# Multi-head graph attention followed by a graph convolution on dense adjacency

A Trainium2 kernel in raw Bass, and a series of changes to it. Each change is traced through the code, then its result is given.

The nodes are handled in `NT` = 16 tiles of 128 rows, in `NG` = 4 groups of `G` = 4; one `ps_adj` bank holds eight 128-column blocks, which is `NT // 2`. In the first phase the scalar engine normalises each tile, the tensor engine transposes it, and the vector engine's `copy_hT` places it in one of four slots of `hT`, a view of `work`. The tensor engine then forms `seq`, transposes the adjacency tile, and once per group uses PSUM bank 6 to compute the attention scores, which reach `s12`, `st_grp` and `st_rows`. Later phases build step masks per head, accumulate the attention sums in PSUM, apply the output projection, and run two adjacency products. Every order between engines comes from counting semaphores, some of which are primed by `start_rings` or `sem_inc` so that the first trips pass.

## The inputs

The reference program's inputs, by name, type and shape:

~~~text
x: float32 [2048, 512]
adj: float32 [2048, 2048]
L0_gnn_W_seq: float32 [512, 512]
L0_gnn_a1: float32 [32]
L0_gnn_a2: float32 [32]
L0_gnn_W_out: float32 [512, 512]
L0_gnn_b_out: float32 [512]
~~~

## The kernel

This version passes the check below. Parts that the changes do not touch are left out, as marked.

~~~python
from contextlib import ExitStack
import concourse.bass as bass
from concourse import mybir
P = 128
F32 = mybir.dt.float32
BF16 = mybir.dt.bfloat16
F16 = mybir.dt.float16
FP8 = mybir.dt.float8e4
U32 = mybir.dt.uint32
U8 = mybir.dt.uint8
ALU = mybir.AluOpType
ACT = mybir.ActivationFunctionType
AX_X = mybir.AxisListType.X
ds = bass.ds
class Semaphores:
    def __init__(self, sem):
        self.settled = sem("settled")
        self.w_in = sem("w_in")
        self.a_in = sem("a_in")
        self.x_first = sem("x_first")
        self.x_rest = sem("x_rest")
        self.adj_in0 = sem("adj_in0")
# ... lines 23 to 118 left out
def gat_gcn(nc, x, adj, w_seq, a1, a2, w_out, b_out, out):
    N, D = x.shape
    DH = a1.shape[0]
    H = D // DH
    NT = N // P
    KC = D // P
    G = 4
    NG = NT // G
    HALF = N // 2
    TU = NT // 2
    CJ = 4
    NCH = NT // CJ
    NPART = 3
    W33 = DH + 1
    SLOT = H * W33
    ALPHA = 0.2
    EPS = 1e-5
    BIG = 2.0 ** 90
    TINY = 2.0 ** -50
    G_SCALE = 2.0 ** 10
    Z_SCALE = 2.0 ** 5
    LO_SCALE = 2.0 ** 11
    ONE8 = 0x38
    DVE_JT = ((3, 11), (3, 11))
    DVE_PER_HEAD = len(DVE_JT[0]) + len(DVE_JT[1])
    s1_dram = nc.dram_tensor("s1_rows", [H, N], F32, kind="Internal").ap()
    with ExitStack() as ctx:
        def sb(name, shape, dt):
            return ctx.enter_context(nc.sbuf_tensor(name, shape, dt))
        def sem(name):
            return ctx.enter_context(nc.semaphore(name))
        adj_t = sb("adj_t", [P, NT, N], FP8)
        adj_n = sb("adj_n", [P, NT, N], FP8)
        nodes = sb("nodes", [P, NT, SLOT], F32)
        wmat = sb("wmat", [P, KC, D], F32)
        masks = sb("masks", [P, 32768], FP8)
        small_bufs = sb("small_bufs", [P, 3 * N], BF16)
        rows = sb("rows", [P, 2, HALF], F32)
        work = sb("work", [P, 8192], F32)
        ident = sb("ident", [P, P], F32)
        ident_b = sb("ident_b", [P, P], BF16)
        ones_b = sb("ones_b", [P, P], BF16)
        zeros_b = sb("zeros_b", [P, NT], BF16)
        ones_p = sb("ones_p", [P, P], F32)
        ones_f = sb("ones_f", [2 * H, P], F32)
        a12 = sb("a12", [P, 2, DH], F32)
        w12 = sb("w12", [P, KC, 2 * H], F32)
        stats = sb("stats", [P, G, 6], F32)
        mv = sb("mv", [P, G, 2], F32)
        std = sb("std", [P, G], F32)
        rstd = sb("rstd", [P, NT], F32)
        nmr = sb("nmr", [P, NT], F32)
        rowsum = sb("rowsum", [P, NT], F32)
        empty = sb("empty", [P, NT], F32)
        colsum = sb("colsum", [P, NT], F32)
        dinv = sb("dinv", [P, NT], F32)
        dsum = sb("dsum", [P, NT], F32)
        st_grp = sb("st_grp", [2 * H, G * P], F32)
        s_grp = sb("s_grp", [P, G, 2 * H], F32)
        s12 = sb("s12", [P, NT, 2 * H], F32)
        gmax = sb("gmax", [2 * H, NG], F32)
        smax = sb("smax", [2 * H, 1], F32)
        dmax = sb("dmax", [2 * H, 2 * H], F32)
        cmax = sb("cmax", [P, H], F32)
        tdiff = sb("tdiff", [P, NT, H], F32)
        tsum = sb("tsum", [P, NT, H], F32)
        tmin = sb("tmin", [P, NT, H], F32)
        v2 = sb("v2", [P, NT, 2, H], F32)
        u2 = sb("u2", [P, NT, 2, H], F32)
        n_empty = sb("n_empty", [P, 1], F32)
        kall = sb("kall", [P, NT, H], F32)
        nall = sb("nall", [P, NT, H], F32)
        s2cmp = sb("s2cmp", [P, NT, H], F32)
        kbias = sb("kbias", [P, 2, NT], F32)
        negs2 = sb("negs2", [P, 2, NT], F32)
        rden = sb("rden", [P, 2, TU], F32)
        x_slot = nodes[:, :, 0:D]
        seq = nodes[:, :, :].rearrange("p t (h c) -> p t h c", c=W33)
        stage = masks[:, :].bitcast(F32)
        adj_in = stage[:, 0:2 * N].rearrange("p (b n) -> p b n", b=2)
        adj_b = stage[:, 2 * N:3 * N].bitcast(BF16).rearrange("p (b n) -> p b n", b=2)
        h_buf = stage[:, 3 * N:3 * N + 2 * D].rearrange("p (b n) -> p b n", b=2)
        adj_t8 = adj_t[:, :, :].bitcast(U8)
# ... lines 202 to 204 left out
        g_parts = masks[:, :].bitcast(F16).rearrange("p (t s n) -> p t s n", s=2, n=D)
        wa_tmp = small_bufs[:, 0:2 * KC * D].bitcast(F32).rearrange("p (k h d) -> p k h d", k=KC, d=DH)
        s_buf = small_bufs[:, 0:2 * N].rearrange("p (b t i) -> p b t i", b=2, t=NT)
        a_buf = small_bufs[:, 0:N].bitcast(FP8).rearrange("p (b t i) -> p b t i", b=2, t=NT)
        z_tmp = small_bufs[:, 2 * N:2 * N + 4 * D].bitcast(F32).rearrange("p (b n) -> p b n", b=2)
        o_tmp = small_bufs[:, N:N + 4 * D].bitcast(F32).rearrange("p (b n) -> p b n", b=2)
        st_rows = rows[0:2 * H, :, :].rearrange("p b n -> p (b n)")
        hT = work[:, 0:KC * G * P].rearrange("p (k n) -> p k n", k=KC)
        VALS = NPART * NT * 2 * W33
        parts = work[:, 0:2 * VALS].rearrange("p (b q t s c) -> p b q t s c", b=2, q=NPART, t=NT, s=2)
# ... lines 215 to 219 left out
        def pair(n):
            return work[:, 2 * D * n:2 * D * n + 2 * D].rearrange("p (b n) -> p b n", b=2)
# ... lines 222 to 227 left out
        ps = ctx.enter_context(nc.psum_tensor("ps", [P, 8, 512], F32))
        ps_adj = [ps[:, 4 + b, :].bitcast(BF16).rearrange("p (t i) -> p t i", i=P) for b in range(2)]
        acc = [ps[:, 4 * b:4 * b + 4, :].rearrange("p b (t c) -> p (b t) c", t=2) for b in range(2)]
        s = Semaphores(sem)
        def x_loads(t, b):
            return 8 * (t - b) + 16
        def settle(eng):
            eng.sem_inc(s.settled, 1)
        def start_rings(eng, *names):
            for name in names:
                eng.sem_inc(name, 2)
        block = ctx.enter_context(nc.Block())
        @block.sync
        def _(sp):
# ... lines 242 to 249 left out
            sp.dma_start(adj_in[:, 1, :], adj_tiles[1]).then_inc(s.adj_in1, 16)
            for g in range(2, NG):
                sp.dma_start(x_slot[:, g * G:(g + 1) * G, :], x_t[g]).then_inc(s.x_rest, 16)
            with sp.Fori(0, NT // 2 - 1) as i:
# ... lines 254 to 256 left out
                sp.dma_start(adj_in[:, 1, :], adj_tiles[ds(2 * i + 3, 1)].rearrange("a p n -> (a p) n")).then_inc(s.adj_in1, 16)
            sp.wait_ge(s.rows_sb, NG)
            sp.wait_ge(s.small, 1)
            sp.dma_start(s1_dram, st_rows[0:H, :]).then_inc(s.rows_out, 16)
            sp.wait_ge(s.rows_out, 16)
            sp.dma_start(rows[:, 0, :], s1_dram[0:1, 0:HALF].partition_broadcast(P)).then_inc(s.row_in0, 16)
            sp.dma_start(rows[:, 1, :], s1_dram[0:1, HALF:N].partition_broadcast(P)).then_inc(s.row_in1, 16)
            sp.wait_ge(s.seq_ps, NT)
            sp.dma_start(wmat[:, :, :], w_out.rearrange("(k p) n -> p k n", p=P)).then_inc(s.wo_in, 16)
            with sp.Fori(0, H - 1) as h:
# ... lines 267 to 292 left out
        def _(pool):
            nc.gpsimd.memset(ident[:, :], 0.0).then_inc(s.consts0, 1)
            nc.gpsimd.memset(ones_b[:, :], 1.0).then_inc(s.consts, 1)
            nc.gpsimd.memset(ones_f[:, :], 1.0).then_inc(s.consts, 1)
# ... lines 297 to 301 left out
            pool.wait_ge(s.consts, 5)
            nc.gpsimd.tensor_copy(ident_b[:, :], ident[:, :]).then_inc(s.consts, 1)
            pool.wait_ge(s.w_in, 16)
            pool.wait_ge(s.a_in, 32)
            for n in range(2):
                if n:
                    pool.wait_ge(s.wa_red, n)
                nc.gpsimd.tensor_tensor(wa_tmp, wmat[:, :, :].rearrange("p k (h d) -> p k h d", d=DH),
                                        a12[:, n, :].unsqueeze(1).unsqueeze(1).broadcast_to([P, KC, H, DH]),
# ... lines 311 to 333 left out
            def add_x(t, b):
                pool.wait_ge(s.q_ready, t + 1)
                pool.wait_ge(s.xr_in0 if b == 0 else s.xr_in1, x_loads(t, b))
                settle(pool)
                nc.gpsimd.tensor_tensor(x_slot[:, ds(t, 1), :].rearrange("p a n -> p (a n)"), nbuf[:, b, :],
                                        xr[:, b, :], ALU.add).then_inc(s.x1_ready, 1)
            def low_part(t, b):
                pool.wait_ge(s.ghi, t + 1)
                settle(pool)
                nc.gpsimd.tensor_tensor(g_parts[:, ds(t, 1), 1, :].rearrange("p a n -> p (a n)"), xb[:, b, :],
                                        g_parts[:, ds(t, 1), 0, :].rearrange("p a n -> p (a n)"), ALU.subtract)\
                    .then_inc(s.glo, 1)
# ... lines 346 to 354 left out
        def _(act):
            def sqrt_var(g):
                act.wait_ge(s.var_ready, g + 1)
                nc.scalar.activation(std[:, :], mv[:, :, 1], ACT.Sqrt).then_inc(s.std_ready, 1)
            def relu_tile(t, b):
                nc.scalar.activation(h_buf[:, b, :], x_slot[:, ds(t, 1), :].rearrange("p a n -> p (a n)"), ACT.Relu,
                                     bias=nmr[:, ds(t, 1)], scale=rstd[:, ds(t, 1)]).then_inc(s.h_ready, 1)
            def cast_adj(t, b):
                act.wait_ge(s.adj_in0 if b == 0 else s.adj_in1, x_loads(t, b))
                settle(act)
                nc.scalar.activation(adj_n8[:, ds(t, 1), :].rearrange("p a n -> p (a n)"), adj_in[:, b, :], ACT.Copy,
                                     scale=float(ONE8), accum_out=rowsum[:, ds(t, 1)]).then_inc(s.adj_cast, 1)
            def tiles(g, last):
                for k in range(G):
                    t = G * g + k
                    b = k % 2
                    if not (last and k == G - 1):
                        cast_adj(t + 1, 1 - b)
                    if not (last and k >= G - 2):
                        act.wait_ge(s.ln_ready, g + (1 if k < G - 2 else 2))
                        act.wait_ge(s.hT_ps, t + 3)
                        settle(act)
                        relu_tile(t + 2, b)
                    if k == 1 and not last:
                        sqrt_var(g + 1)
                    act.wait_ge(s.seq_ps, t + 1)
                    settle(act)
                    nc.scalar.activation(seq[:, ds(t, 1), :, 0:DH].rearrange("p a h c -> p (a h) c"),
                                         ps[:, 2 + b, :].rearrange("p (h c) -> p h c", c=DH), ACT.Copy)\
                        .then_inc(s.seq_sb, 1)
                    act.wait_ge(s.at_ps1, t + 3)
                    settle(act)
                    nc.scalar.activation(adj_t8[:, NT // 2:NT, ds(P * t, P)], ps_adj[1], ACT.Copy, scale=float(ONE8))\
                        .then_inc(s.at_sb1, 1)
# ... lines 389 to 403 left out
            def unit(h, b, ih):
                act.wait_ge(s.row_in0 if ih == 0 else s.row_in1, 16 * h + 16)
                act.wait_ge(s.bias_ready, h + 1)
                for c in range(NCH):
                    act.wait_ge(s.mask_used, 2 * NCH * h + NCH * ih + c + 1)
                    settle(act)
                    todo = [k for k in range(CJ) if c * CJ + k not in DVE_JT[ih]]
                    for k in todo:
                        step = nc.scalar.activation(mM[:, c, k, :], rows[:, ih, :], ACT.Sigmoid,
                                                    bias=kbias[:, b, c * CJ + k:c * CJ + k + 1], scale=BIG,
                                                    saturate=False)
                    step.then_inc(s.steps, 1)
# ... lines 416 to 421 left out
            for n in range(4):
                act.wait_ge(s.ne_ps, n + 1)
                nc.scalar.activation(ne_row[:, n * 512:(n + 1) * 512], ps[:, 4 + n, :], ACT.Copy, saturate=False).then_inc(s.ne_sb, 1)
            def pack_hidden(t, k):
                b = k % 2
                act.wait_ge(s.hid_ps, t + 1)
                settle(act)
                nc.scalar.activation(hid[:, b, :].rearrange("p (h c) -> p h c", c=DH),
                                     seq[:, ds(t, 1), :, 0:DH].rearrange("p a h c -> p (a h) c"), ACT.Copy)\
                    .then_inc(s.hid_cp, 1)
            def hidden_T(t, k):
                b = k % 2
                act.wait_ge(s.hid_ps, t + 3)
                act.wait_ge(s.o_ps, t + 1)
                nc.scalar.activation(hT2[:, b, :], ps[:, b, :], ACT.Copy).then_inc(s.hid_T, 1)
            def scaled_relu(t, b):
                act.wait_ge(s.glo, t + 1)
                settle(act)
                nc.scalar.activation(xb[:, b, :], x_slot[:, ds(t, 1), :].rearrange("p a n -> p (a n)"), ACT.Relu,
                                     bias=nmr[:, ds(t, 1)], scale=rstd[:, ds(t, 1)]).then_inc(s.xg_ready, 1)
            def sqrt2(g):
                act.wait_ge(s.ln2_var, g + 1)
                nc.scalar.activation(std[:, :], mv[:, :, 1], ACT.Sqrt).then_inc(s.ln2_std, 1)
            def out_group(g, first=False, last=False):
                for k in range(G):
                    b = k % 2
                    t = G * g + k
                    if not (last and k >= G - 2):
                        pack_hidden(t + 2, k)
                    if not (last and k == G - 1):
                        hidden_T(t + 1, k + 1)
                    if k == 0 and not first:
                        sqrt2(g - 1)
                    act.wait_ge(s.t_ready, t + 3)
                    nc.scalar.activation(nbuf[:, b, :], tbuf[:, b, :], ACT.Exp).then_inc(s.e_ready, 1)
                    if not first:
                        if k == 0:
                            act.wait_ge(s.ln2_ready, g)
# ... lines 460 to 465 left out
            out_group(0, first=True)
            with act.Fori(1, NG - 1) as g:
                out_group(g)
            out_group(NG - 1, last=True)
            sqrt2(NG - 1)
            act.wait_ge(s.ln2_ready, NG)
            for k in range(G):
                scaled_relu(NT - G + k, k % 2)
            with act.Fori(0, NT // 2) as i:
                for b in range(2):
                    t = 2 * i + b
                    act.wait_ge(s.z_ps, t + 3)
                    act.wait_ge(s.zlo, t + 1)
                    settle(act)
                    nc.scalar.activation(z_tmp[:, b, :], ps[:, b, :], ACT.Copy, scale=dsum[:, ds(t, 1)])\
                        .then_inc(s.z_cp, 1)
        @block.tensor
        def _(pe):
            def transpose_h(t, k):
                pe.wait_ge(s.h_ready, t + 1)
                for c in range(KC):
                    last = nc.tensor.transpose(ps[:, k % 2, c * P:(c + 1) * P], h_buf[:, k % 2, c * P:(c + 1) * P],
                                               ident[:, :])
                last.then_inc(s.hT_ps, 1)
            def tiles(g, last):
                for k in range(G):
                    t = G * g + k
                    b = k % 2
                    if not (last and k == G - 1):
                        transpose_h(t + 1, k + 1)
                    pe.wait_ge(s.hT_sb, t + 1)
                    if k == G - 1:
                        pe.wait_ge(s.wa_red, 2)
                        pe.wait_ge(s.sT_sb, g + 1)
                        settle(pe)
                        for n in range(G):
                            for c in range(KC):
                                mm = nc.tensor.matmul(ps[:, 6, n * 2 * H:(n + 1) * 2 * H],
                                                      hT[:, c, n * P:(n + 1) * P], w12[:, c, :],
                                                      start=(c == 0), stop=(c == KC - 1))
                        mm.then_inc(s.s12_ps, 1)
                    pe.wait_ge(s.seq_sb, t + 1)
                    for c in range(KC):
                        mm = nc.tensor.matmul(ps[:, 2 + b, :], hT[:, c, k * P:(k + 1) * P], wmat[:, c, :],
                                              start=(c == 0), stop=(c == KC - 1))
                    mm.then_inc(s.seq_ps, 1)
                    pe.wait_ge(s.adj_filled, t + 1)
                    for half in range(2):
                        pe.wait_ge((s.at_sb0, s.at_sb1)[half], t + 2)
                        for j in range(NT // 2):
                            jt = half * (NT // 2) + j
                            tr = nc.tensor.transpose(ps_adj[half][:, j, :], adj_b[:, b, jt * P:(jt + 1) * P],
                                                     ident_b[:, :])
                        if half == 0:
                            tr.then_inc(s.at_ps0, 1)
                        if half == 0 and k == G - 1:
                            pe.wait_ge(s.s12_sb, 2 * g + 2)
                            settle(pe)
                            for n in range(G):
                                st = nc.tensor.transpose(ps[0:2 * H, 6, n * P:(n + 1) * P], s_grp[:, n, :],
                                                         ident[:, :])
                            st.then_inc(s.sT_ps, 1)
                    tr.then_inc(s.at_ps1, 1)
                    for j in range(NT):
                        mm = nc.tensor.matmul(ps[:, 7, j:j + 1],
                                              adj_b[:, b, j * P:(j + 1) * P],
                                              ones_b[:, 0:1], start=False, stop=False, skip_group_check=True)
                    mm.then_inc(s.adj_read, 1)
            start_rings(pe, s.hT_ps, s.at_ps1, s.adj_read)
            pe.wait_ge(s.consts, 6)
            nc.tensor.matmul(ps[:, 7, 0:NT], ones_b[:, :], zeros_b[:, :], start=True, stop=False,
                             skip_group_check=True).then_inc(s.col_ps, 1)
            transpose_h(0, 0)
            pe.wait_ge(s.w_in, 16)
            with pe.Fori(0, NG - 1) as g:
                tiles(g, False)
            tiles(NG - 1, True)
            pe.wait_ge(s.small, 2)
            nc.tensor.matmul(ps[:, 6, 0:H], ones_f[:, :], dmax[:, H:2 * H], start=True, stop=True)\
                .then_inc(s.cmax_ps, 1)
            nc.tensor.matmul(ps[:, 6, H:H + NT], ones_p[:, :], empty[:, :], start=True, stop=True)\
                .then_inc(s.ne_cnt, 1)
            pe.wait_ge(s.small, 3)
            pe.wait_ge(s.dinv_small, 2)
            pe.sem_inc(s.mask_used, NCH)
            pe.sem_inc(s.acc_free, 2)
            def unit(h, b, ih):
                u = 2 * h + ih
                pe.wait_ge(s.vals_ready, h + 1)
                pe.wait_ge(s.acc_free, u + 1)
                for c in range(NCH):
                    q = NCH * u + c
                    pe.wait_ge(s.m_ready, q + 1)
                    settle(pe)
                    for k in range(CJ):
                        jt = c * CJ + k
                        for side in range(2):
                            if k == 0 and side == 1:
                                pe.wait_ge(s.n_ready, q + 1)
                                settle(pe)
                            mask = mN if side else mM
                            for t in range(TU):
                                mm = nc.tensor.matmul(
                                    acc[ih][:, t, 0:NPART * 2 * W33].rearrange("p (q s c) -> p q s c", q=NPART, s=2)[:, :, side, :],
                                    mask[:, c, k, t * P:(t + 1) * P], halves[:, b, :, jt, side, :, 1],
                                    start=(jt == 0 and side == 0 and t % 2 == 0),
                                    stop=(jt == NT - 1), skip_group_check=True)
                    mm.then_inc(s.mask_used, 1)
            with pe.Fori(0, H // 2) as hp:
                for b in range(2):
# ... lines 576 to 579 left out
            for n in range(4):
                nc.tensor.matmul(ps[:, 4 + n, :], ones_b[:, :],
                                 diag.rearrange("p t c -> p (t c)")[:, n * 512:(n + 1) * 512],
                                 start=True, stop=True).then_inc(s.ne_ps, 1)
            start_rings(pe, s.hid_ps, s.o_ps, s.z_ps, s.y_ps)
            pe.wait_ge(s.wo_in, 16)
            def transpose_hidden(t, k):
                pe.wait_ge(s.hid_cp, t + 1)
                pe.wait_ge(s.hid_T, t + 1)
                for c in range(KC):
                    tr = nc.tensor.transpose(ps[:, k % 2, c * P:(c + 1) * P], hid[:, k % 2, c * P:(c + 1) * P],
                                             ident[:, :])
                tr.then_inc(s.hid_ps, 1)
            def out_group(g, last):
                for k in range(G):
                    b = k % 2
                    t = G * g + k
                    if not (last and k == G - 1):
                        transpose_hidden(t + 1, k + 1)
                    pe.wait_ge(s.hid_T, t + 3)
                    pe.wait_ge(s.t_ready, t + 1)
                    for c in range(KC):
                        mm = nc.tensor.matmul(ps[:, 2 + b, :], hT2[:, b, c * P:(c + 1) * P], wmat[:, c, :],
                                              start=(c == 0), stop=(c == KC - 1))
                    mm.then_inc(s.o_ps, 1)
            transpose_hidden(0, 0)
            with pe.Fori(0, NG - 1) as g:
                out_group(g, False)
            out_group(NG - 1, True)
            with pe.Fori(0, NT // 2) as i:
                for b in range(2):
# ... lines 611 to 613 left out
                    for jt in range(NT):
                        pe.wait_ge(s.glo, jt + 3)
                        for part in range(2):
                            mm = nc.tensor.matmul(ps[:, b, :], s_buf[:, b, jt, :], g_parts[:, jt, part, :],
                                                  start=(jt == 0 and part == 0), stop=(jt == NT - 1 and part == 1))
                    mm.then_inc(s.z_ps, 1)
            with pe.Fori(0, NT // 2) as i:
                for b in range(2):
                    t = 2 * i + b
                    pe.wait_ge(s.a_ready, t + 1)
                    pe.wait_ge(s.y_sb, t + 1)
                    settle(pe)
                    for jt in range(NT):
                        pe.wait_ge(s.zlo, jt + 3)
                        for part in range(2):
                            mm = nc.tensor.matmul(ps[:, 2 + 2 * b + part, :], a_buf[:, b, jt, :],
                                                  z_parts[:, jt, part, :], start=(jt == 0), stop=(jt == NT - 1))
                    mm.then_inc(s.y_ps, 1)
        @block.vector
        def _(dve):
            def norm_stats(g):
                for k in range(G):
                    t = G * g + k
                    st = nc.vector.bn_stats(stats[:, k, :],
                                            x_slot[:, ds(t, 1), :].rearrange("p a n -> p (a n)"))
                st.then_inc(s.st_done, 1)
                dve.wait_ge(s.st_done, g + 1)
                settle(dve)
                for k in range(G):
                    ag = nc.vector.bn_aggr(mv[:, k, :], stats[:, k, :])
                ag.then_inc(s.ag_done, 1)
                dve.wait_ge(s.ag_done, g + 1)
                nc.vector.tensor_scalar(mv[:, :, 1], mv[:, :, 1], EPS, None, ALU.add).then_inc(s.var_ready, 1)
            def norm_scales(g):
                dve.wait_ge(s.std_ready, g + 1)
                settle(dve)
                nc.vector.reciprocal(rstd[:, ds(G * g, G)], std[:, :]).then_inc(s.rs_done, 1)
                dve.wait_ge(s.rs_done, g + 1)
                nc.vector.scalar_tensor_tensor(out=nmr[:, ds(G * g, G)], in0=mv[:, :, 0], scalar=-1.0,
                                               in1=rstd[:, ds(G * g, G)], op0=ALU.mult, op1=ALU.mult)\
                    .then_inc(s.ln_ready, 1)
            def copy_hT(t, k):
                dve.wait_ge(s.hT_ps, t + 3)
                nc.vector.tensor_copy(hT[:, :, (k % G) * P:(k % G + 1) * P],
                                      ps[:, k % 2, :].rearrange("p (c n) -> p c n", c=KC)).then_inc(s.hT_sb, 1)
            def fill_rows(t, b):
                dve.wait_ge(s.adj_cast, t + 1)
                nc.vector.tensor_scalar(empty[:, ds(t, 1)], rowsum[:, ds(t, 1)], 0.0, None, ALU.is_equal)\
                    .then_inc(s.empty_done, 1)
                dve.wait_ge(s.empty_done, t + 1)
                dve.wait_ge(s.adj_read, t + 1)
                nc.vector.tensor_scalar(adj_b[:, b, :], adj_n8[:, ds(t, 1), :].rearrange("p a n -> p (a n)"),
                                        1.0 / ONE8, empty[:, ds(t, 1)], ALU.mult, ALU.max).then_inc(s.adj_filled, 1)
            def sum_wa(n):
                dve.wait_ge(s.wa_mul, n + 1)
                nc.vector.reduce_sum(w12[:, :, n * H:(n + 1) * H], wa_tmp, AX_X).then_inc(s.wa_red, 1)
            def tiles(g, last, first=False):
                for k in range(G):
                    t = G * g + k
                    b = k % 2
                    if first and k < 2:
                        sum_wa(k)
                    if not (last and k == G - 1):
                        if k == G - 1:
                            dve.wait_ge(s.s12_ps, g + 1)
                            dve.wait_ge(s.seq_ps, t)
                            settle(dve)
                        copy_hT(t + 1, k + 1)
                        fill_rows(t + 1, 1 - b)
                    if k == G - 1:
                        dve.wait_ge(s.s12_ps, g + 1)
                        settle(dve)
                        nc.vector.tensor_copy(s_grp[:, :, :], ps[:, 6, 0:G * 2 * H].rearrange("p (t c) -> p t c", t=G))\
                            .then_inc(s.s12_sb, 1)
                        nc.vector.tensor_copy(s12[:, ds(G * g, G), :],
                                              ps[:, 6, 0:G * 2 * H].rearrange("p (t c) -> p t c", t=G))\
                            .then_inc(s.s12_sb, 1)
                        dve.wait_ge(s.sT_ps, g + 1)
                        nc.vector.tensor_copy(st_grp[:, :], ps[0:2 * H, 6, :]).then_inc(s.sT_sb, 1)
                        dve.wait_ge(s.sT_sb, g + 2)
                        nc.vector.tensor_scalar(st_rows[:, ds(G * P * g, G * P)].bitcast(U32), st_grp[:, :].bitcast(U32),
                                                0xFFFFFFFE, None, ALU.bitwise_and).then_inc(s.rows_sb, 1)
                        nc.vector.reduce_max(gmax[:, ds(g, 1)], st_grp[:, :], AX_X).then_inc(s.gmax_done, 1)
                    if k == 0 and not last:
                        norm_stats(g + 1)
                    if k == 1 and not last:
                        norm_scales(g + 1)
                    dve.wait_ge(s.at_ps0, t + 1)
                    nc.vector.tensor_scalar(adj_t8[:, 0:NT // 2, ds(P * t, P)], ps_adj[0], float(ONE8), None, ALU.mult)\
                        .then_inc(s.at_sb0, 1)
            start_rings(dve, s.at_sb0)
            dve.sem_inc(s.sT_sb, 1)
            dve.wait_ge(s.x_first, 16)
            norm_stats(0)
            norm_scales(0)
            copy_hT(0, 0)
            fill_rows(0, 0)
            dve.wait_ge(s.x_rest, 16 * (NG - 1))
            tiles(0, False, first=True)
            with dve.Fori(1, NG - 1) as g:
                tiles(g, False)
            tiles(NG - 1, True)
            dve.wait_ge(s.gmax_done, NG)
            nc.vector.reduce_max(smax[:, :], gmax[:, :], AX_X).then_inc(s.small, 1)
            dve.wait_ge(s.s12_sb, 2 * NG)
            nc.vector.tensor_scalar(s2cmp[:, :, :], s12[:, :, H:2 * H], TINY, None, ALU.add).then_inc(s.cmp_ready, 1)
            dve.wait_ge(s.small, 1)
            nc.vector.tensor_scalar(dmax[:, :], ident[0:2 * H, 0:2 * H], smax[:, 0:1], None, ALU.mult)\
                .then_inc(s.small, 1)
            dve.wait_ge(s.cmp_ready, 1)
            nc.vector.tensor_scalar(s2cmp[:, :, :].bitcast(U32), s2cmp[:, :, :].bitcast(U32), 1, None, ALU.bitwise_or)\
                .then_inc(s.cmp_ready, 1)
            dve.wait_ge(s.cmp_ready, 2)
            nc.vector.tensor_scalar(kall[:, :, :], s2cmp[:, :, :], BIG, None, ALU.mult).then_inc(s.all_ready, 1)
            nc.vector.tensor_scalar(nall[:, :, :], s2cmp[:, :, :], -1.0, None, ALU.mult).then_inc(s.all_ready, 1)
            dve.wait_ge(s.cmax_ps, 1)
            dve.wait_ge(s.ne_cnt, 1)
            nc.vector.tensor_copy(cmax[:, :], ps[:, 6, 0:H]).then_inc(s.small, 1)
            dve.wait_ge(s.small, 3)
            c_all = cmax[:, :].unsqueeze(1).broadcast_to([P, NT, H])
            nc.vector.tensor_tensor(tdiff[:, :, :], s12[:, :, H:2 * H], c_all, ALU.subtract).then_inc(s.small, 1)
            nc.vector.tensor_tensor(tsum[:, :, :], s12[:, :, 0:H], c_all, ALU.add).then_inc(s.small, 1)
            def head_scalars(h, b):
                nc.vector.tensor_copy(kbias[:, b, :], kall[:, :, ds(h, 1)].rearrange("p t a -> p (t a)"))
                nc.vector.tensor_copy(negs2[:, b, :], nall[:, :, ds(h, 1)].rearrange("p t a -> p (t a)"))\
                    .then_inc(s.bias_ready, 1)
            def head_values(h, b):
                for side in range(2):
                    last = nc.vector.tensor_tensor(
                        parts[:, b, 0, :, side, :], seq[:, :, ds(h, 1), :].rearrange("p t a c -> p t (a c)"),
                        v2[:, :, side, ds(h, 1)].broadcast_to([P, NT, W33]), ALU.mult)
                last.then_inc(s.prep, 1)
            def head_rest(h, b, part):
                dve.wait_ge(s.prep, 2 * h + part)
                op = nc.vector.tensor_tensor(parts[:, b, part, :, :, :], parts[:, b, part - 1, :, :, :],
                                             halves[:, b, part - 1, :, :, :, 1], ALU.subtract)
                op.then_inc(s.prep if part == 1 else s.vals_ready, 1)
# ... lines 751 to 761 left out
            head_rest(0, 0, 2)
            nc.vector.reduce_sum(n_empty[:, :], ps[:, 6, H:H + NT], AX_X).then_inc(s.dinv_small, 1)
            dve.wait_ge(s.dinv_small, 1)
            dve.wait_ge(s.adj_read, NT + 2)
            nc.vector.tensor_scalar(colsum[:, :], ps[:, 7, 0:NT], n_empty[:, 0:1], None, ALU.subtract)\
                .then_inc(s.dinv_small, 1)
            dve.wait_ge(s.dinv_small, 2)
# ... lines 769 to 771 left out
            nc.vector.tensor_scalar(colsum[:, :], colsum[:, :], 0.5, 1.0, ALU.mult, ALU.add).then_inc(s.dinv_small, 1)
            def unit(h, b, ih, u, first, last):
                def step(c):
                    if any(c * CJ <= j < (c + 1) * CJ for j in DVE_JT[ih]):
                        dve.wait_ge(s.mask_used, NCH * u + c + 1)
                        settle(dve)
                    for j in DVE_JT[ih]:
                        if c * CJ <= j < (c + 1) * CJ:
                            nc.vector.tensor_scalar(mM[:, c, j - c * CJ, :], rows[:, ih, :], negs2[:, b, j:j + 1], None,
                                                    ALU.is_gt, saturate=False).then_inc(s.m_dve, 1)
# ... lines 782 to 785 left out
                for c in range(NCH):
                    q = NCH * u + c
                    adj_c = adj_t[:, c * CJ:(c + 1) * CJ, ih * HALF:(ih + 1) * HALF].bitcast(U32)
                    done = sum(j < (c + 1) * CJ for j in DVE_JT[ih])
                    if not (isinstance(before, int) and before + done == 0):
                        dve.wait_ge(s.m_dve, before + done)
                    dve.wait_ge(s.steps, q + 1)
# ... lines 793 to 797 left out
                    nc.vector.tensor_tensor(mN[:, c, :, :].bitcast(U32), mM[:, c, :, :].bitcast(U32), adj_c,
                                            ALU.bitwise_xor).then_inc(s.n_ready, 1)
                    if ih == 0 and c == 1 and not last:
                        dve.wait_ge(s.mask_used, NCH * (u + 1))
                        dve.wait_ge(s.vals_ready, h + 1)
                        settle(dve)
                        head_values(h + 1, 1 - b)
                    if ih == 0 and c == 2 and not last:
# ... lines 806 to 814 left out
            def reduce_unit(u, ih):
                dve.wait_ge(s.mask_used, NCH * (u + 2))
                if not isinstance(u, int) or u > 0:
                    dve.wait_ge(s.hidden_ready, u)
                nc.vector.reduce_sum(red[:, ih, :, :, :].rearrange("p t s c -> p t (s c)"),
                                     acc[ih][:, :, 0:NPART * 2 * W33].rearrange("p t (q c) -> p t c q", q=NPART),
                                     AX_X).then_inc(s.acc_free, 1)
            def divide_unit(u, ih):
                dve.wait_ge(s.summed, u + 1)
                nc.vector.reciprocal(rden[:, ih, :], fin[:, :, DH]).then_inc(s.recip, 1)
            def pair_of_heads(hp, first=False, last=False):
                for b in range(2):
                    for ih in range(2):
                        unit(2 * hp + b, b, ih, 4 * hp + 2 * b + ih, first, last and b == 1)
# ... lines 829 to 832 left out
            U = 2 * H
# ... lines 834 to 847 left out
            def tile_of(buf, t):
                return buf[:, ds(t, 1), :].rearrange("p a n -> p (a n)")
            def norm2_scales(g):
                dve.wait_ge(s.ln2_std, g + 1)
                settle(dve)
                nc.vector.reciprocal(rstd[:, ds(G * g, G)], std[:, :]).then_inc(s.ln2_small, 1)
                dve.wait_ge(s.ln2_small, 2 * g + 1)
                nc.vector.scalar_tensor_tensor(out=rstd[:, ds(G * g, G)], in0=rstd[:, ds(G * g, G)], scalar=G_SCALE,
                                               in1=dinv[:, ds(G * g, G)], op0=ALU.mult, op1=ALU.mult)\
                    .then_inc(s.ln2_small, 1)
                dve.wait_ge(s.ln2_small, 2 * g + 2)
                nc.vector.scalar_tensor_tensor(out=nmr[:, ds(G * g, G)], in0=mv[:, :, 0], scalar=-1.0,
                                               in1=rstd[:, ds(G * g, G)], op0=ALU.mult, op1=ALU.mult)\
                    .then_inc(s.ln2_ready, 1)
            def high_part(t, b):
                dve.wait_ge(s.xg_ready, t + 1)
                nc.vector.tensor_copy(g_parts[:, ds(t, 1), 0, :].rearrange("p a n -> p (a n)"), xb[:, b, :])\
                    .then_inc(s.ghi, 1)
            def out_group(g, first=False):
                for k in range(G):
                    b = k % 2
                    t = G * g + k
                    dve.wait_ge(s.o_ps, t + 3)
                    nc.vector.tensor_tensor(tbuf[:, b, :], ps[:, 2 + b, :], b_row, ALU.add).then_inc(s.t_ready, 1)
                    if k == 0 and not first:
                        norm2_scales(g - 1)
# ... lines 874 to 898 left out
            def true_columns(buf, t):
                return nc.vector.tensor_tensor(
                    buf, adj_t[:, :, :].bitcast(U32)[:, :, ds(P // 4 * t, P // 4)],
                    ne_cols[:, ds(P // 4 * t, P // 4)].unsqueeze(1).broadcast_to([P, NT, P // 4]), ALU.bitwise_and)
            def build_s(t, b):
                true_columns(col_buf.bitcast(U32), t).then_inc(s.col_true, 1)
                dve.wait_ge(s.col_true, t + 1)
                dve.wait_ge(s.z_ps, t + 1)
                nc.vector.tensor_tensor(s_buf[:, b, :, :], col_buf.bitcast(U8), adj_n8[:, :, ds(P * t, P)],
                                        ALU.add).then_inc(s.s_sum, 1)
                dve.wait_ge(s.s_sum, t + 1)
                nc.vector.scalar_tensor_tensor(out=tile_of(s_buf[:, b], t), in0=ident_b[:, :], scalar=2.0 * ONE8,
                                               in1=tile_of(s_buf[:, b], t), op0=ALU.mult, op1=ALU.add)\
                    .then_inc(s.s_ready, 1)
            def copy_a(t, b):
                dve.wait_ge(s.y_ps, t + 1)
                true_columns(a_buf[:, b, :, :].bitcast(U32), t).then_inc(s.a_ready, 1)
            def split_z(t, b):
                dve.wait_ge(s.z_cp, t + 3)
                nc.vector.tensor_scalar(z_parts[:, ds(t, 1), 0, :].rearrange("p a n -> p (a n)"), z_tmp[:, b, :],
                                        1.0 / LO_SCALE, None, ALU.mult).then_inc(s.zhi, 1)
                dve.wait_ge(s.zhi, t + 1)
                nc.vector.scalar_tensor_tensor(out=z_parts[:, ds(t, 1), 1, :].rearrange("p a n -> p (a n)"),
                                               in0=z_parts[:, ds(t, 1), 0, :].rearrange("p a n -> p (a n)"),
                                               scalar=-LO_SCALE, in1=z_tmp[:, b, :], op0=ALU.mult, op1=ALU.add)\
                    .then_inc(s.zlo, 1)
# ... lines 925 to 934 left out
            def finish_y(t, b, i):
                dve.wait_ge(s.y_ps, t + 3)
                dve.wait_ge((s.out_done0, s.out_done1)[b], 16 * i + 16)
                nc.vector.scalar_tensor_tensor(out=o_tmp[:, b, :], in0=ps[:, 2 + 2 * b, :], scalar=1.0 / Z_SCALE,
                                               in1=tile_of(x_slot, t), op0=ALU.mult, op1=ALU.add)\
                    .then_inc(s.y_hi, 1)
                dve.wait_ge(s.y_hi, t + 1)
                nc.vector.scalar_tensor_tensor(out=o_tmp[:, b, :], in0=ps[:, 3 + 2 * b, :],
                                               scalar=1.0 / (Z_SCALE * LO_SCALE), in1=o_tmp[:, b, :],
                                               op0=ALU.mult, op1=ALU.add).then_inc(s.y_sb, 1)
# ... lines 945 to 953 left out
_INS = ["x", "adj", "L0_gnn_W_seq", "L0_gnn_a1", "L0_gnn_a2", "L0_gnn_W_out", "L0_gnn_b_out"]
def kernel(**inputs):
# ... lines 956 to 960 left out
    for name in _INS:
        a = np.ascontiguousarray(inputs[name])
        arrays[f"in_{name}"] = a
        args.append(nc.dram_tensor(f"in_{name}", a.shape, mybir.dt.from_np(a.dtype), kind="ExternalInput").ap())
    out = nc.dram_tensor("out", inputs["x"].shape, F32, kind="ExternalOutput").ap()
# ... lines 966 to 969 left out
~~~

## The check

Each version is built for the chip and then run in the instruction-level simulator with its race detector on. The run must end, and the outputs must be finite and agree with the reference within bounds. A version can fail by a data race (a PSUM bank conflict among them), a semaphore race, a deadlock, NaN or inf, wrong values, a read of memory that it has not written, or a refusal by the build. The simulator fills memory that was never written with NaN and refuses most reads of bytes that still belong to an earlier tile.

## Change 1, to the kernel above

~~~diff
--- before.py
+++ after.py
@@ -174,7 +174,6 @@
         dinv = sb("dinv", [P, NT], F32)
         dsum = sb("dsum", [P, NT], F32)
         st_grp = sb("st_grp", [2 * H, G * P], F32)
-        s_grp = sb("s_grp", [P, G, 2 * H], F32)
         s12 = sb("s12", [P, NT, 2 * H], F32)
         gmax = sb("gmax", [2 * H, NG], F32)
         smax = sb("smax", [2 * H, 1], F32)
@@ -494,21 +493,18 @@
                     if not (last and k == G - 1):
                         transpose_h(t + 1, k + 1)
                     pe.wait_ge(s.hT_sb, t + 1)
-                    if k == G - 1:
-                        pe.wait_ge(s.wa_red, 2)
-                        pe.wait_ge(s.sT_sb, g + 1)
-                        settle(pe)
-                        for n in range(G):
-                            for c in range(KC):
-                                mm = nc.tensor.matmul(ps[:, 6, n * 2 * H:(n + 1) * 2 * H],
-                                                      hT[:, c, n * P:(n + 1) * P], w12[:, c, :],
-                                                      start=(c == 0), stop=(c == KC - 1))
-                        mm.then_inc(s.s12_ps, 1)
                     pe.wait_ge(s.seq_sb, t + 1)
                     for c in range(KC):
                         mm = nc.tensor.matmul(ps[:, 2 + b, :], hT[:, c, k * P:(k + 1) * P], wmat[:, c, :],
                                               start=(c == 0), stop=(c == KC - 1))
                     mm.then_inc(s.seq_ps, 1)
+                    if k == G - 1:
+                        pe.wait_ge(s.wa_red, 2)
+                        pe.wait_ge(s.s12_sb, g + 2)
+                        for c in range(KC):
+                            mm = nc.tensor.matmul(ps[0:2 * H, 6, :], w12[:, c, :], hT[:, c, :],
+                                                  start=(c == 0), stop=(c == KC - 1))
+                        mm.then_inc(s.sT_ps, 1)
                     pe.wait_ge(s.adj_filled, t + 1)
                     for half in range(2):
                         pe.wait_ge((s.at_sb0, s.at_sb1)[half], t + 2)
@@ -518,19 +514,18 @@
                                                      ident_b[:, :])
                         if half == 0:
                             tr.then_inc(s.at_ps0, 1)
-                        if half == 0 and k == G - 1:
-                            pe.wait_ge(s.s12_sb, 2 * g + 2)
-                            settle(pe)
-                            for n in range(G):
-                                st = nc.tensor.transpose(ps[0:2 * H, 6, n * P:(n + 1) * P], s_grp[:, n, :],
-                                                         ident[:, :])
-                            st.then_inc(s.sT_ps, 1)
                     tr.then_inc(s.at_ps1, 1)
                     for j in range(NT):
                         mm = nc.tensor.matmul(ps[:, 7, j:j + 1],
                                               adj_b[:, b, j * P:(j + 1) * P],
                                               ones_b[:, 0:1], start=False, stop=False, skip_group_check=True)
                     mm.then_inc(s.adj_read, 1)
+                pe.wait_ge(s.sT_sb, g + 1)
+                settle(pe)
+                for k in range(G):
+                    tr = nc.tensor.transpose(ps[:, 6, k * 2 * H:(k + 1) * 2 * H], st_grp[:, k * P:(k + 1) * P],
+                                             ident[0:2 * H, 0:2 * H])
+                tr.then_inc(s.s12_ps, 1)
             start_rings(pe, s.hT_ps, s.at_ps1, s.adj_read)
             pe.wait_ge(s.consts, 6)
             nc.tensor.matmul(ps[:, 7, 0:NT], ones_b[:, :], zeros_b[:, :], start=True, stop=False,
@@ -541,6 +536,7 @@
                 tiles(g, False)
             tiles(NG - 1, True)
             pe.wait_ge(s.small, 2)
+            pe.wait_ge(s.s12_sb, NG + 2)
             nc.tensor.matmul(ps[:, 6, 0:H], ones_f[:, :], dmax[:, H:2 * H], start=True, stop=True)\
                 .then_inc(s.cmax_ps, 1)
             nc.tensor.matmul(ps[:, 6, H:H + NT], ones_p[:, :], empty[:, :], start=True, stop=True)\
@@ -673,24 +669,15 @@
                     b = k % 2
                     if first and k < 2:
                         sum_wa(k)
+                    if k == G - 1 and not last:
+                        dve.wait_ge(s.sT_ps, g + 1)
                     if not (last and k == G - 1):
-                        if k == G - 1:
-                            dve.wait_ge(s.s12_ps, g + 1)
-                            dve.wait_ge(s.seq_ps, t)
-                            settle(dve)
                         copy_hT(t + 1, k + 1)
                         fill_rows(t + 1, 1 - b)
                     if k == G - 1:
-                        dve.wait_ge(s.s12_ps, g + 1)
-                        settle(dve)
-                        nc.vector.tensor_copy(s_grp[:, :, :], ps[:, 6, 0:G * 2 * H].rearrange("p (t c) -> p t c", t=G))\
-                            .then_inc(s.s12_sb, 1)
-                        nc.vector.tensor_copy(s12[:, ds(G * g, G), :],
-                                              ps[:, 6, 0:G * 2 * H].rearrange("p (t c) -> p t c", t=G))\
-                            .then_inc(s.s12_sb, 1)
                         dve.wait_ge(s.sT_ps, g + 1)
                         nc.vector.tensor_copy(st_grp[:, :], ps[0:2 * H, 6, :]).then_inc(s.sT_sb, 1)
-                        dve.wait_ge(s.sT_sb, g + 2)
+                        dve.wait_ge(s.sT_sb, g + 1)
                         nc.vector.tensor_scalar(st_rows[:, ds(G * P * g, G * P)].bitcast(U32), st_grp[:, :].bitcast(U32),
                                                 0xFFFFFFFE, None, ALU.bitwise_and).then_inc(s.rows_sb, 1)
                         nc.vector.reduce_max(gmax[:, ds(g, 1)], st_grp[:, :], AX_X).then_inc(s.gmax_done, 1)
@@ -701,8 +688,10 @@
                     dve.wait_ge(s.at_ps0, t + 1)
                     nc.vector.tensor_scalar(adj_t8[:, 0:NT // 2, ds(P * t, P)], ps_adj[0], float(ONE8), None, ALU.mult)\
                         .then_inc(s.at_sb0, 1)
-            start_rings(dve, s.at_sb0)
-            dve.sem_inc(s.sT_sb, 1)
+                dve.wait_ge(s.s12_ps, g + 1)
+                nc.vector.tensor_copy(s12[:, ds(G * g, G), :],
+                                      ps[:, 6, 0:G * 2 * H].rearrange("p (t c) -> p t c", t=G)).then_inc(s.s12_sb, 1)
+            start_rings(dve, s.at_sb0, s.s12_sb)
             dve.wait_ge(s.x_first, 16)
             norm_stats(0)
             norm_scales(0)
@@ -715,7 +704,7 @@
             tiles(NG - 1, True)
             dve.wait_ge(s.gmax_done, NG)
             nc.vector.reduce_max(smax[:, :], gmax[:, :], AX_X).then_inc(s.small, 1)
-            dve.wait_ge(s.s12_sb, 2 * NG)
+            dve.wait_ge(s.s12_sb, NG + 2)
             nc.vector.tensor_scalar(s2cmp[:, :, :], s12[:, :, H:2 * H], TINY, None, ALU.add).then_inc(s.cmp_ready, 1)
             dve.wait_ge(s.small, 1)
             nc.vector.tensor_scalar(dmax[:, :], ident[0:2 * H, 0:2 * H], smax[:, 0:1], None, ALU.mult)\
~~~

The change computes the transposed scores straight from `w12` and `hT`, copies them to `st_grp`, and derives `s12` by transposing `st_grp` back, dropping `s_grp`. Two things are to be checked: whether the re-counted `s12_sb`, `sT_ps`, `sT_sb` and `s12_ps` waits order every reuse of bank 6 and `st_grp` without a deadlock, and whether `copy_hT` overwrites `hT` only after its last reader.

`start_rings(dve, s.at_sb0, s.s12_sb)` primes `s12_sb` to 2, and each group's `s12` copy adds 1. The score matmuls wait for `g + 2`, so from group 1 they follow the previous group's `s12` copy out of bank 6. With `sT_sb` no longer primed, `g + 1` means this group's `st_grp` copy, so the transposes overwrite bank 6 after it was read. The next `st_grp` copy waits for `sT_ps`, whose matmul followed the `s12` copy and so the transposes that read `st_grp`. After the loop `s12_sb` is 2 + 4 = 6, exactly `NG + 2` for both waiters. No circle forms: `sT_ps` is raised before the adjacency work, and the vector engine raises `at_sb0` before it waits for `s12_ps`.

At k = 3 `copy_hT` refills slot 0 after `dve.wait_ge(s.sT_ps, g + 1)`. The score matmul reads all four slots and now follows the group's four `seq` matmuls. Matmuls complete in program order, so `sT_ps` covers every reader. Slots 1 to 3 are refilled in the next group, behind the same wait.

Verdict: it passes the check.

Result: the version passed the check.

## Change 2, to the kernel above

~~~diff
--- before.py
+++ after.py
@@ -531,6 +531,12 @@
                                               adj_b[:, b, j * P:(j + 1) * P],
                                               ones_b[:, 0:1], start=False, stop=False, skip_group_check=True)
                     mm.then_inc(s.adj_read, 1)
+                pe.wait_ge(s.sT_sb, g + 1)
+                settle(pe)
+                for k in range(G):
+                    tr = nc.tensor.transpose(ps[:, 6, k * 2 * H:(k + 1) * 2 * H], st_grp[:, k * P:(k + 1) * P],
+                                             ident[0:2 * H, 0:2 * H])
+                tr.then_inc(s.s12_ps, 1)
             start_rings(pe, s.hT_ps, s.at_ps1, s.adj_read)
             pe.wait_ge(s.consts, 6)
             nc.tensor.matmul(ps[:, 7, 0:NT], ones_b[:, :], zeros_b[:, :], start=True, stop=False,
~~~

The change adds, at the end of the tensor engine's `tiles`, transposes of `st_grp` into bank 6 and a second `s12_ps` increment per group. Two things are to be checked: whether the wait `s.sT_sb, g + 1` holds these transposes until that group's `st_grp` is written and bank 6 has been read, and whether the vector engine's `s12_ps` waits still match the matmuls they guard.

`dve.sem_inc(s.sT_sb, 1)` primes `sT_sb`, so group 0's `st_grp` copy raises it from 1 to 2; the vector engine's own wait after that copy is `g + 2`. The added `pe.wait_ge(s.sT_sb, g + 1)` asks for 1 at g = 0 and passes on the priming alone. The tensor engine's earlier `pe.wait_ge(s.s12_sb, 2 * g + 2)` covers the `s_grp` and `s12` copies, which come before the `st_grp` copy. That copy starts only after `sT_ps`, and the tensor engine's remaining wait in the trip, on `at_sb1`, concerns the scalar engine. Nothing orders the new read of `st_grp` after its write: a data race in group 0. The same transposes also write bank 6 while that copy may be reading it, but their operand `st_grp` is read before any result lands there.

For `s12_ps`, each group now adds 2. Group 0 leaves 2, which already meets the wait `g + 1` = 2 of group 1, so `copy_hT` and the bank 6 copies there lose their guard. This second fault belongs to group 1 and is reached later.

Verdict: it fails with a data race.

Result: the version failed with a data race.

~~~text
RaceCondition: Single-core race (core 0)
READ(st_grp) without proper synchronization with prior op WRITE(st_grp) which is DVE instruction #45, but this READ is only synchronized with DVE instructions through #44.
Prior Instruction I-3198 : DVE TensorCopy wait:S[sT_ps]>=1 out=[dt.float32@st_grp_set:[[512, 32], [1, 512]]] in=[dt.float32@ps_set+3072:[[4096, 32], [1, 512]]]  update:S[sT_sb]++1
Current Instruction I-1365 :  PE Matmult out=[dt.float32@ps_set+3072:[[4096, 128], [1, 32]]] in=[dt.float32@ident_set:[[128, 32], [1, 32]], dt.float32@st_grp_set:[[512, 32], [1, 128]]] start_tensor_calc=True stop_tensor_calc=True is_transpose=True tile_size=(32, 128) tile_position=(0, 0) 
~~~

## Change 3, on top of change 1

~~~diff
--- before.py
+++ after.py
@@ -536,7 +536,6 @@
                 tiles(g, False)
             tiles(NG - 1, True)
             pe.wait_ge(s.small, 2)
-            pe.wait_ge(s.s12_sb, NG + 2)
             nc.tensor.matmul(ps[:, 6, 0:H], ones_f[:, :], dmax[:, H:2 * H], start=True, stop=True)\
                 .then_inc(s.cmax_ps, 1)
             nc.tensor.matmul(ps[:, 6, H:H + NT], ones_p[:, :], empty[:, :], start=True, stop=True)\
~~~

The change removes the tensor engine's wait for `s12_sb` to reach `NG + 2` before the matmuls that feed `cmax` and `n_empty`. Two things are to be checked: whether `small` reaching 2 implies that the last copy from bank 6 into `s12` has finished, and whether it also implies that the last copy from bank 6 into `st_grp` has finished.

In the version it starts from, `s12_sb` is primed to 2 and gains 1 per `s12` copy, so it reaches `NG + 2` = 6 only when all four copies have finished. The vector engine waits for that value itself, in `dve.wait_ge(s.s12_sb, NG + 2)`, before it issues the `s2cmp` instruction. The `dmax` instruction, which raises `small` from 1 to 2, stands behind that wait in the same stream. A tensor engine that has seen `pe.wait_ge(s.small, 2)` therefore writes `ps[:, 6, 0:H]` after the last copy from bank 6 into `s12`.

The last `st_grp` copy raises `sT_sb` to 4. The tensor engine waited for `s.sT_sb, g + 1` = 4 at the end of `tiles(NG - 1, True)`, before the final transposes and so before the `cmax` matmul. The vector engine also waited for `sT_sb` at 4 before the last `gmax` reduction, and `gmax_done` at `NG` gates `smax`, the first increment of `small`. Both readers of bank 6 are finished, and removing a wait leaves no new circle.

Verdict: it passes the check.

Result: the version passed the check.
